# A change to a kernel

A Trainium2 kernel in raw Bass. Each change is traced through the code before it is run; then its result is given, and at the end why.

## The inputs

From the reference program:

~~~python
kernel_name = 'mk_conv_preact_d2_conv_nchw128_a2fc7b'
~~~

The reference program's inputs, by name, type and shape:

~~~text
x: float32 [16, 128, 64, 64]
L0_conv_w_conv: float32 [128, 128, 3, 3]
L0_conv_w_off: float32 [18, 128, 3, 3]
L0_conv_b_off: float32 [18]
L0_conv_w_mask: float32 [9, 128, 3, 3]
L0_conv_b_mask: float32 [9]
L1_conv_ln1_g: float32 [128]
L1_conv_ln1_b: float32 [128]
L1_conv_skip_scale: float32 [128]
L1_conv_skip_scale2: float32 [128]
L1_conv_ln2_g: float32 [128]
L1_conv_ln2_b: float32 [128]
L1_conv_in_proj_w: float32 [512, 128]
L1_conv_conv_w: float32 [256, 1, 3, 3]
L1_conv_conv_b: float32 [256]
L1_conv_x_proj_w: float32 [4, 40, 256]
L1_conv_dt_w: float32 [4, 256, 8]
L1_conv_dt_b: float32 [4, 256]
L1_conv_A_logs: float32 [1024, 16]
L1_conv_Ds: float32 [1024]
L1_conv_out_norm_g: float32 [256]
L1_conv_out_norm_b: float32 [256]
L1_conv_out_proj_w: float32 [128, 256]
L1_conv_cab_w1: float32 [42, 128, 3, 3]
L1_conv_cab_b1: float32 [42]
L1_conv_cab_w2: float32 [128, 42, 3, 3]
L1_conv_cab_b2: float32 [128]
L1_conv_ca_w1: float32 [4, 128, 1, 1]
L1_conv_ca_b1: float32 [4]
L1_conv_ca_w2: float32 [128, 4, 1, 1]
L1_conv_ca_b2: float32 [128]
~~~

## The kernel

This version passes the check below. Parts that the changes do not touch are left out, as marked.

~~~python
import numpy as np
from contextlib import ExitStack
import concourse.bass as bass
from concourse import mybir
from concourse.alu_op_type import AluOpType as ALU
F32 = mybir.dt.float32
I32 = mybir.dt.int32
ACT = mybir.ActivationFunctionType
AXIS = mybir.AxisListType
C = 128
H = W = 64
L = H * W
TAPS = 9
PH = H + 2
# ... lines 15 to 17 left out
TILE = 128
TILES = L // TILE
GT = 3
GROUPS = TAPS // GT
NOFF = 2 * TAPS + TAPS
ROW = 512
CH = L // ROW
# ... lines 25 to 27 left out
N = 16
R = 8
# ... lines 30 to 32 left out
CM = C // 3
HALF = 64
CM2 = HALF + CM
PAIRS = 6
OB = 32
OFFS = 3 * OB
CS = C // 30
PART = 512
PARTS = L // PART
# ... lines 42 to 46 left out
PACK = {}
def _pack(**widths):
    at = 0
    for name, width in widths.items():
        PACK[name] = (at, width)
        at += width
    return at
PACK_N = _pack(ident=128, group=128, woff=3 * OFFS, off_sum=NOFF, wconv=TAPS * C, in_proj=4 * C, proj_b=2 * PB, proj_c=2 * PC,
# ... lines 55 to 61 stand in the diff
        def sb(name, shape, dt=F32):
# ... lines 63 to 66 left out
        comb_dram = nc.dram_tensor("comb_dram", [C, TAPS * C], F32, kind="Internal").ap()
        pack = sb("pack", [128, PACK_N])
        def wt(name):
            at, width = PACK[name]
            return pack[:, at:at + width]
        ident = wt("ident")
        boff = sb("boff", [OFFS, 1])
# ... lines 74 to 90 left out
        pool_sum = sb("pool_sum", [128, CH + 2])
# ... lines 92 to 99 left out
        XS, PBC, ACC, SCR = 0, 2 * L, 4 * L, 6 * L
        arena = sb("arena", [128, SCR + (2 * 2 * 4 + 2) * PART])
        def carve(at, *shape):
            view = arena[0:shape[0], at:at + int(np.prod(shape[1:]))]
            if len(shape) == 3:
                view = view.rearrange("p (a b) -> p a b", a=shape[1])
            if len(shape) == 4:
                view = view.rearrange("p (a b c) -> p a b c", a=shape[1], b=shape[2])
            return view
# ... lines 109 to 113 left out
        step_x = carve(SCR + 16 * PART, 128, 2, PART)
        def bufs(par, j):
            s = scratch[:, 2 * par + j, :].rearrange("p (i n) -> p i n", i=4)
            return s[:, 0, :], s[:, 1, :], s[:, 2, :], s[:, 3, :], step_x[:, j, :]
# ... lines 118 to 152 stand in the diff
            gn_in gn_mean gn_scale xg_ready mean_done centred_ready square_ready var_done scale_ready scaled_ready
            ln_ready inner_done inner_ready projected_zero proj_done proj_ready taps_done inner2_ready pb_done pb_copied pc_done pc_copied bc_made acc_init
            z_done z_used soft_ready poly_ready step_ready flag_in flag_psum flag_set decay_ready decay_used
# ... lines 156 to 162 stand in the diff
                   "v": nc.vector.alloc_register("fast_v"), "pe": nc.tensor.alloc_register("fast_pe")}
        block = ctx.enter_context(nc.Block())
        padded_v = padded[:, :].rearrange("p (h w) -> p h w", h=PH)
        hidden_v = hidden.rearrange("p (h w) -> p h w", h=PH)
        projected_v = projected.rearrange("p (h w) -> p h w", h=PH)
        def wide(ap):
            return ap.rearrange("p (h w) -> p h w", w=W)
        def piece(ap, q):
            return ap[:, q * ROW:(q + 1) * ROW]
        def inner_rows(ap, q):
            return ap[:, 1 + 8 * q:9 + 8 * q, 1:1 + W]
        def tap_rows(ap, q, n):
            return ap[:, 8 * q + n // 3:8 * q + n // 3 + 8, n % 3:n % 3 + W]
        def part_of(ap, k, c):
            at = c if k < 2 else PARTS - 1 - c
# ... lines 178 to 187 left out
        def own_wait(engine):
            engine.sem_inc(S["waits_passed"], 1)
# ... lines 190 to 201 left out
        def walk_tiles(engine, tile):
            tile(0, 0, True)
            tile(1, 1, True)
            with engine.Fori(1, TILES // 2 - 1) as h:
                for par in range(2):
                    tile(2 * h + par, par, True)
            tile(TILES - 2, 0, True)
# ... lines 209 to 214 stand in the diff
                                (cab1b[:, :], cab1b_in), (ca1b[:, :], ca1b_in),
                                (decay[:, :, :].rearrange("p k n -> p (k n)"), logs_in),
# ... lines 217 to 226 stand in the diff
                sp.wait_ge(S["rows_ready"], (a + 1) * 16)
                own_wait(sp)
                sp.wait_ge(S["rows_zero"], a + 1)
                sp.wait_ge(S["tiles_done"], a + SEED["tiles_done"])
                own_wait(sp)
                for dy in range(2):
                    for dx in range(2):
# ... lines 234 to 240 stand in the diff
                own_wait(sp)
                sp.dma_start(one_image(x1_dram, b), image[:, :]).then_inc(S["x1_saved"], 16)
                sp.wait_ge(S["x1_saved"], (b + 1) * 16)
                own_wait(sp)
                if with_next:
                    sp.wait_ge(S["xg_ready"], b + 1)
                    own_wait(sp)
                    sp.dma_start(image[:, :], one_image(x_in, b + 1)).then_inc(S["x_again"], 16)
                sp.wait_ge(S["term_used"], (b + 1) * UNITS * 2 * N + SEED["term_used"])
                own_wait(sp)
                sp.wait_ge(S["step_ready"], (b + 1) * UNITS * 2)
                own_wait(sp)
# ... lines 253 to 278 stand in the diff
            act.wait_ge(S["logs_ready"], 1)
            act.activation(decay[:, :, :], decay[:, :, :], ACT.Exp).then_inc(S["init_done"], 1)
            def exp_and_log():
                own_wait(act)
                act.preload_act_table_set("natural_log_exp_and_others")
            def inv_sqrt(dst, src, bias, scale=1.0):
# ... lines 285 to 291 stand in the diff
                for q in range(H // 4):
                    act.wait_ge(S["trans_done"], a * 16 + q + 1)
# ... lines 294 to 307 stand in the diff
                tile = a * TILES + t
                act.wait_ge(S["t_done"], tile * GROUPS + m + 1 + SEED["t_done"])
                if m == 0:
                    act.wait_ge(S["conv_done"], tile + SEED["conv_done"])
                act.copy(samples_t[:, m * GT:(m + 1) * GT, :],
                         psum[:, T_BANK + m % 2, 0:GT * TILE].rearrange("p (n k) -> p n k", n=GT)).then_inc(S["t_used"], 1)
            def soft(b, k, c, par, j):
                unit = (b * K + k) * PARTS + c
                e, l, sq, r, u = bufs(par, j)
                bias = wt("dt_b")[:, 2 * k + j:2 * k + j + 1]
                act.wait_ge(S["z_done"], 2 * unit + j + 1)
                act.wait_ge(S["term_used"], 2 * N * (unit - 1) + SEED["term_used"])
                act.activation(e, psum[:, Z_BANK + j, :], ACT.Abs, bias=bias)
                act.activation(r, psum[:, Z_BANK + j, :], ACT.Relu, bias=bias).then_inc(S["z_used"], 1)
                act.drain()
                act.activation(e, e, ACT.Exp, scale=-1.0)
                act.drain()
# ... lines 325 to 335 stand in the diff
                            act.activation(squares[:, s % 2, :], piece(src, s), ACT.Square).then_inc(S["square_ready"], 1)
# ... lines 337 to 351 stand in the diff
                                   bias=wt("conv_b")[:, 1:2]).then_inc(S["inner2_ready"], 1)
                    act.wait_ge(S["inner_done"], b * CH + q + 1)
                    act.activation(piece(inner_x[:, 0, :], q), psum[:, 4 + q % 2, :], ACT.Silu,
                                   bias=wt("conv_b")[:, 0:1]).then_inc(S["inner_ready"], 1)
                for q in range(CH):
                    act.wait_ge(S["pb_done"], b * CH + q + 1)
                    act.copy(piece(proj_b, q), psum[0:PB, q % 2, :]).then_inc(S["pb_copied"], 1)
                    act.wait_ge(S["pc_done"], b * CH + q + 1)
                    act.copy(piece(proj_c[0:PC, :], q), psum[0:PC, 2 + q % 2, :]).then_inc(S["pc_copied"], 1)
# ... lines 361 to 405 left out
                for q in range(CH):
                    for j in range(2):
                        act.wait_ge(S["gate_done"], b * 2 * CH + 2 * q + j + 1)
                        act.activation(piece(gate[:, j, :], q), psum[:, 4 + 2 * (q % 2) + j, :], ACT.Silu).then_inc(S["gate_ready"], 1)
                exp_and_log()
                act.wait_ge(S["x1_loaded"], (b + 1) * 16)
                act.wait_ge(S["oscaled"], (b + 1) * CH)
                act.activation(mixed, x1, ACT.Identity, scale=gn[:, 4:5], bias=gn[:, 5:6]).then_inc(S["mixed_init"], 1)
                layer_norm(1, centred2, wt("ln2_b"))
                act.wait_ge(S["hidden_zero"], b + 1)
                for q in range(CH):
                    act.wait_ge(S["hidden_done"], b * CH + q + 1)
                    act.activation(inner_rows(hidden_v[0:CM, :, :], q), wide(psum[0:CM, q % 2, :]), ACT.Gelu, bias=cab1b[0:CM, 0:1])
                    act.activation(hidden_v[HALF:CM2, 1 + 8 * q:9 + 8 * q, 0:W], wide(psum[HALF:CM2, q % 2, :]), ACT.Gelu,
                                   bias=cab1b[HALF:CM2, 0:1]).then_inc(S["hidden_ready"], 1)
                for q in range(CH):
                    act.wait_ge(S["branch_done"], b * CH + q + 1)
                    act.activation(piece(branch, q), psum[:, 2 + q % 2, :], ACT.Identity, bias=wt("cab_b2"),
                                   accum_out=pool_sum[:, q:q + 1]).then_inc(S["branch_ready"], 1)
                act.wait_ge(S["sq_done"], b + 1)
# ... lines 426 to 433 stand in the diff
            walk_tiles(act, prologue_tile)
# ... lines 435 to 442 stand in the diff
        def _(pool):
# ... lines 444 to 447 left out
            for name, value in SEED.items():
                pool.sem_inc(S[name], value)
            pool.drain().then_inc(S["consts"], 1)
            def pre0(a):
                pool.memset(rows[:, 0:1, :], 0.0)
                pool.memset(rows[:, PH - 1:PH, :], 0.0).then_inc(S["rows_zero"], 1)
                pool.drain()
                pool.memset(wide(offsets_t[0:OB, :])[:, :, 0:1], 0.0)
                pool.drain()
                pool.memset(wide(offsets_t[2 * OB:3 * OB, :])[:, :, W - 1:W], 0.0).then_inc(S["offt_zero"], 1)
            def gather(a, t, par, m):
                if m == 0:
                    pool.wait_ge(S["index_now_set"], a * TILES + t + 1)
                    own_wait(pool)
                u = (par + m) % 2
                pool.wait_ge(S["t_done"], (a * TILES + t) * GROUPS + m - 1 + SEED["t_done"])
                own_wait(pool)
                for n in range(GT):
                    at = m * GT + n
                    pool.indirect_dma_start(gathered[:, u, n, :], None, table,
# ... lines 468 to 473 stand in the diff
                    gather(a, 0, 0, m)
# ... lines 475 to 479 left out
            def layer1(b, with_next):
                def unit_of(k, c, par, after):
# ... lines 482 to 493 left out
                    def sums(step, j):
                        e, l, sq, r, u = bufs(par, j)
                        pool.wait_ge(S["term_ready"], 2 * (unit * N + step) + j + 1 + SEED["term_ready"])
                        own_wait(pool)
                        to = part_of(acc[:, j, :], k, c)
                        pool.tensor_add(to, to, local(sq, k)).then_inc(S["term_used"], 1)
# ... lines 500 to 506 left out
                    with pool.Else():
# ... lines 508 to 518 stand in the diff
                    poly(b, 0, 0, 0, j)
                walk(pool, unit_of)
# ... lines 521 to 527 stand in the diff
                gather(0, t, par, 2)
# ... lines 529 to 534 left out
            prologue_tile(TILES - 2, 0)
            prologue_tile(TILES - 1, 1, False)
            if B > 1:
# ... lines 538 to 544 stand in the diff
            layer1(B - 1, False)
        @block.vector
        def _(v):
            v.wait_ge(S["consts"], 1)
            v.wait_ge(S["loaded"], 16 * 8)
            logs = decay[:, :, :].rearrange("p k n -> p (k n)")
            v.tensor_scalar(logs, logs, LOG_MAX, None, ALU.min).then_inc(S["logs_ready"], 1)
            v.tensor_mul(comb, comb, wt("in_proj")[:, 0:C].rearrange("p (o d) -> p o d", o=1)
                         .broadcast_to([128, TAPS, C])).then_inc(S["comb_made"], 1)
            v.wait_ge(S["init_done"], 1)
            v.tensor_scalar(logs, logs, -1.0, None, ALU.mult)
            v.tensor_reduce(d_sum[:, :], wt("d_skip").rearrange("p (k j) -> p j k", j=2), AXIS.X, ALU.add)
            v.drain()
# ... lines 558 to 564 stand in the diff
                v.drain()
                v.bn_aggr(to[:, 0:2], bn[:, :, :])
                v.drain()
                v.scalar_tensor_tensor(to[:, 1:2], to[:, 0:1], to[:, 0:1], to[:, 1:2], ALU.mult, ALU.add).then_inc(S[s_in], 1)
                v.wait_ge(S[s_mean], a + 1)
                v.tensor_copy(to[:, 0:2], psum[:, 7, 0:2])
                v.drain()
# ... lines 572 to 583 stand in the diff
                    pix = psum[:, u, 0:16 * NOFF].rearrange("p (t n) -> p t n", n=NOFF)
                    v.tensor_add(place[:, u * half:(u + 1) * half, :].rearrange("p (t n) a -> p t (n a)", n=TAPS),
                                 pix[:, :, 0:2 * TAPS],
                                 grid[:, 2 * u * half:2 * (u + 1) * half].rearrange("p (t n) -> p t n", n=2 * TAPS))
                    last = v.tensor_copy(mask[:, u * half:(u + 1) * half].rearrange("p (t n) -> p t n", n=TAPS),
                                         pix[:, :, 2 * TAPS:NOFF])
                last.then_inc(S["mask_in"], 1)
# ... lines 591 to 624 left out
                v.drain().then_inc(S["pre_done"], 2)
            def indices(t, par):
                v.tensor_copy(index_now[:, par, :], index[:, bass.ds(t * TAPS, TAPS)]).then_inc(S["index_now_set"], 1)
            def weigh(a, t, par, m):
                u = (par + m) % 2
                v.wait_ge(gather_done[u], 16 * GT * ((a * TILES + t - par) * GROUPS // 2 + (GROUPS * par + m) // 2 + 1))
# ... lines 631 to 634 left out
            def add_tile(a, t):
                tile = a * TILES + t
                v.wait_ge(S["conv_done"], tile + 1 + SEED["conv_done"])
                own_wait(v)
# ... lines 639 to 645 stand in the diff
                v.drain()
                v.scalar_tensor_tensor(gn[:, 5:6], gn[:, 0:1], -1.0, gn[:, 4:5], ALU.mult, ALU.mult)
                def layer_norm(which, src, dst, g):
                    base = b * 2 * CH + which * CH
                    for s in range(CH + 1):
                        if s < CH:
                            v.wait_ge(S["mean_done"], base + s + 1)
                            v.tensor_sub(piece(dst, s), piece(src, s), psum[:, s % 2, :]).then_inc(S["centred_ready"], 1)
                        if s >= 1:
                            v.wait_ge(S["scale_ready"], base + s)
# ... lines 656 to 661 stand in the diff
                        v.wait_ge(S["inner2_ready"], b * CH + q - 1)
                    to = wide(tap_sum[:, q % 2, :])
                    v.tensor_scalar(to, tap_rows(projected_v, q, 0), wt("depthwise")[:, 0:1], None, ALU.mult)
# ... lines 665 to 668 left out
                for q in range(CH):
                    v.wait_ge(S["pc_copied"], b * CH + q + 1)
                    v.tensor_mul(piece(proj_c[PC:2 * PC, :], q), piece(proj_c[0:PC, :], q), piece(proj_b[0:PC, :], q)).then_inc(S["bc_made"], 1)
                for j in range(2):
                    v.tensor_scalar(acc[:, j, :], inner_x[:, j, :], d_sum[:, j:j + 1], None, ALU.mult).then_inc(S["acc_init"], 1)
                def unit_of(k, c, par, after):
# ... lines 675 to 700 left out
                    def scans(step, n):
                        at = unit * N + step
# ... lines 703 to 765 left out
                    v.drain().then_inc(S["tiles_done"], 1)
# ... lines 767 to 780 left out
                for q in range(CH):
                    v.wait_ge(S["gate_ready"], 2 * (b * CH + q + 1))
                    for j in range(2):
                        last = v.scalar_tensor_tensor(piece(acc[:, j, :], q), piece(acc[:, j, :], q), wt("out_b")[:, j:j + 1],
                                                      piece(gate[:, j, :], q), ALU.add, ALU.mult)
# ... lines 786 to 792 stand in the diff
                v.wait_ge(S["branch_ready"], (b + 1) * CH)
# ... lines 794 to 802 stand in the diff
                    indices(t + 1, 1 - par)
# ... lines 804 to 809 left out
            add_tile(0, TILES - 1)
# ... lines 811 to 824 stand in the diff
                for q in range(H // 4):
                    if q >= 2:
                        pe.wait_ge(S["rows_ready"], a * 16 + q - 1)
                    for r in range(4):
# ... lines 829 to 841 stand in the diff
                        own_wait(pe)
                    last = pe.matmul(psum[:, t // 16, (t % 16) * NOFF:(t % 16 + 1) * NOFF], offsets_t[:, t * TILE:(t + 1) * TILE],
# ... lines 844 to 850 stand in the diff
                own_wait(pe)
                pe.wait_ge(S["t_used"], group - (m > 0) + SEED["t_used"])
                own_wait(pe)
                for n in range(GT):
                    for q in range(CORNERS):
                        last = pe.matmul(psum[:, T_BANK + m % 2, n * TILE:(n + 1) * TILE],
                                         gathered[:, (par + m) % 2, n, q * C:(q + 1) * C], ident,
                                         start=q == 0, stop=q == CORNERS - 1)
                last.then_inc(S["t_done"], 1)
            def convolve(a, t):
                tile = a * TILES + t
                pe.wait_ge(S["t_used"], (tile + 1) * GROUPS + SEED["t_used"])
                pe.wait_ge(S["image_done"], tile + SEED["image_done"])
# ... lines 864 to 867 left out
            def step_sizes(b, k, c):
                unit = (b * K + k) * PARTS + c
                for j in range(2):
                    pe.wait_ge(S["z_used"], 2 * unit + j - 1 + SEED["z_used"])
                    own_wait(pe)
# ... lines 873 to 881 stand in the diff
                        if s < CH:
                            if s >= 2:
                                pe.wait_ge(S["centred_ready"], base + s - 1)
                            pe.matmul(psum[:, s % 2, :], mean_c[:, :], piece(src, s), start=True, stop=True).then_inc(S["mean_done"], 1)
                        if s >= 1:
                            pe.wait_ge(S["square_ready"], base + s)
# ... lines 888 to 907 stand in the diff
                    if q >= 2:
                        pe.wait_ge(S["pb_copied"], b * CH + q - 1)
                    for j in range(2):
                        last = pe.matmul(psum[0:PB, q % 2, :], wt("proj_b")[:, j * PB:(j + 1) * PB], piece(inner_x[:, j, :], q), start=j == 0, stop=j == 1)
# ... lines 912 to 919 left out
                def unit_of(k, c, par, after):
# ... lines 921 to 923 left out
                    def spread_b(step, n):
                        pe.wait_ge(S["b_used"], unit * N + step + SEED["b_used"])
# ... lines 926 to 938 left out
                    pe.wait_ge(S["term_ready"], 2 * unit * N + SEED["term_ready"])
# ... lines 940 to 944 left out
                    if with_next and not is_(t, 0):
                        pe.wait_ge(S["image_done"], (b + 1) * TILES + t + SEED["image_done"])
# ... lines 947 to 949 left out
                        last = pe.matmul(psum[0:1, V_BANK, 0:1], one[:, 0:1], fast[:, j:j + 1], start=j == 0, stop=j == 1)
# ... lines 951 to 956 stand in the diff
# ... lines 957 to 959 left out
                    with pe.Else():
# ... lines 961 to 968 stand in the diff
                    pe.wait_ge(S["flag_set"], (b + 1) * UNITS)
                    own_wait(pe)
                    convolve(b + 1, TILES - 1)
                pe.wait_ge(S["term_used"], 2 * (b + 1) * UNITS * N + SEED["term_used"])
# ... lines 973 to 1005 left out
                for q in range(CH):
                    pe.wait_ge(S["ln_ready"], (2 * b + 1) * CH + min(q + 2, CH))
# ... lines 1008 to 1013 left out
                for q in range(CH):
# ... lines 1015 to 1017 left out
                    for n in range(PAIRS):
                        last = pe.matmul(psum[:, 2 + q % 2, :], cab2[:, n * C:(n + 1) * C], tap_rows(hidden_v, q, n // 2 * 3 + n % 2 * 2),
                                         start=n == 0, stop=n == PAIRS - 1)
                    last.then_inc(S["branch_done"], 1)
                pe.wait_ge(S["branch_sum"], b + 1)
# ... lines 1023 to 1029 stand in the diff
                    convolve(0, t - 1)
                turn(0, t, par, 1)
                turn(0, t, par, 2)
            walk_tiles(pe, prologue_tile)
# ... lines 1034 to 1041 stand in the diff
    a = {k: np.asarray(v) for k, v in i.items()}
# ... lines 1043 to 1045 left out
    woff = np.zeros((C, 3, 3, OB), np.float32)
# ... lines 1047 to 1076 left out
    cab1 = np.zeros((C, TAPS, CM2), np.float32)
# ... lines 1078 to 1080 left out
    cab2 = np.zeros((CM2, 3, 2, C), np.float32)
# ... lines 1082 to 1086 left out
    grid = np.stack([2 * t + p // W + n // 3, p % W + n % 3], -1).astype(np.float32).reshape(TILE, -1)
    boff = np.zeros((OFFS, 1), np.float32)
# ... lines 1089 to 1094 left out
def kernel(**inputs):
# ... lines 1096 to 1099 left out
    B = arrays["x"].shape[0]
# ... lines 1101 to 1105 left out
~~~

## The check

Each version is built for the chip and then run in the instruction-level simulator with its race detector on. The run must end, and the outputs must be finite and agree with the reference within bounds. A version can fail by a data race, a semaphore race, a deadlock, NaN or inf, wrong values, a read of memory that it has not written, or a refusal by the build. The simulator fills memory that was never written with NaN and refuses most reads of bytes that still belong to an earlier tile.

## Change 1, to the kernel above

~~~diff
--- before.py
+++ after.py
@@ -55,7 +55,7 @@
                out_proj=2 * C, ca1=CS, depthwise=TAPS, fast_rows=K, dt_b=K * 2, d_skip=K * 2,
                conv_b=2, out_g=2, out_b=2, ln1_g=1, ln1_b=1, ln2_g=1, ln2_b=1, skip=1, skip2=1, cab_b2=1, ca_b2=1)
 SEED = dict(z_used=2, b_used=1, c_used=1, term_used=2 * N + 1, term_ready=1, t_done=2, t_used=1, conv_done=1, image_done=1,
-            post_done=1, tiles_done=1)
+            oproj_done=1, tiles_done=1)
 def build(nc, B, x_in, pack_in, grid_in, boff_in, convw_in, logs_in, dtw_in, cab1_in, cab2_in, ca2_in, cab1b_in, ca1b_in, out):
     ctx = ExitStack()
     with ctx:
@@ -118,35 +118,35 @@
         rows = carve(XS, PH, PH, C)
         offsets_t = carve(PBC + L, OFFS, L)
         x_tmp = carve(ACC, 128, L)
-        place = carve(ACC + L, 128, TILES * TAPS, 2)
-        cell = carve(ACC + L + 576, 128, TILES * TAPS, 2)
-        above = carve(ACC + L + 1152, 128, TILES * TAPS, 2)
-        dist = carve(ACC + L + 1728, 128, 2, TILES * TAPS, 2)
+        place = carve(SCR + 3168, 128, TILES * TAPS, 2)
+        cell = carve(SCR + 3744, 128, TILES * TAPS, 2)
+        above = carve(SCR + 4320, 128, TILES * TAPS, 2)
+        dist = carve(SCR + 4896, 128, 2, TILES * TAPS, 2)
         hat = carve(SCR, 128, 2, TILES * TAPS, 2)
         mask = carve(SCR + 1152, 128, TILES * TAPS)
         ymask = carve(SCR + 1440, 128, 2, TILES * TAPS)
-        grid = carve(SCR + 2016, 128, TILES * TAPS * 2)
+        grid = carve(SCR + 16 * PART, 128, TILES * TAPS * 2)
         cell_i = carve(SCR + 2592, 128, TILES * TAPS * 2).bitcast(I32).rearrange("p (t a) -> p t a", a=2)
         normed = carve(ACC, 128, L)
         centred = carve(ACC + L, 128, L)
-        comb = carve(SCR, 128, TAPS, C)
+        comb = carve(ACC, 128, TAPS, C)
         projected = carve(PBC + 512, 128, PH * PH)
-        tap_sum = carve(SCR + 2304, 128, 2, ROW)
+        tap_sum = carve(ACC + TAPS * C, 128, 2, ROW)
         squares = carve(SCR + 6144, 128, 2, ROW)
         scales = carve(SCR + 7168, 128, 2, ROW)
-        cab2 = carve(XS, CM2, PAIRS * C)
-        cab1 = carve(XS + PAIRS * C, 128, TAPS * CM2)
+        cab2 = carve(SCR + L, CM2, PAIRS * C)
+        cab1 = carve(SCR + L + PAIRS * C, 128, TAPS * CM2)
         x1 = carve(XS + L, 128, L)
         gate = carve(PBC, 128, 2, L)
         squares2 = carve(SCR, 128, 2, 2, ROW)
         mixed = carve(SCR, 128, L)
         centred2 = carve(ACC + L, 128, L)
         hidden = carve(PBC, CM2, PH * PH)
-        branch = carve(PBC + PH * PH, 128, L)
+        branch = carve(XS, 128, L)
         psum = ctx.enter_context(nc.psum_tensor("psum", [128, 8, ROW], F32))
         B_BANK, C_BANK, BC_BANK, Z_BANK, T_BANK, V_BANK = 0, 1, 2, 3, 5, 7
-        names = """consts loaded logs_ready init_done comb_made comb_kept comb_loaded waits_passed
-            x_loaded x_again x1_saved x1_loaded cab_loaded saved
+        names = """consts loaded logs_ready init_done comb_made stored comb_loaded waits_passed
+            x_loaded x_again x1_saved x1_loaded cab_loaded
             stat_in group_mean norm_ready pad_ready trans_done rows_ready rows_zero table_ready
             offt_done offt_zero offt_ready off_ready mask_in mask_exp index_now_set pre_done
             weighted t_done t_used conv_done image_done tiles_done
@@ -156,7 +156,7 @@
             b_done b_used c_done c_used bc_done term_ready term_used
             omean_done ocentred osquare ovar_done oscale oscaled gate_done gate_ready gated oproj_done mixed_init
             mixed_ready hidden_zero hidden_done hidden_ready branch_done branch_ready branch_sum sq_done sq_ready
-            se_done se_ready post_done""".split()
+            se_done se_ready x1_added""".split()
         S = {n: ctx.enter_context(nc.semaphore(n)) for n in names}
         gather_done = [ctx.enter_context(nc.semaphore(f"gather_done_{u}")) for u in range(2)]
         flag_of = {"act": nc.scalar.alloc_register("fast_act"), "pool": nc.gpsimd.alloc_register("fast_pool"),
@@ -209,6 +209,8 @@
             tile(TILES - 1, 1, False)
         def is_(t, number):
             return isinstance(t, int) and t == number
+        def one_image(dram, a):
+            return dram[bass.ds(a, 1), :, :].rearrange("b p l -> (b p) l")
         @block.sync
         def _(sp):
             for here, there in ((pack[:, :], pack_in), (boff[:, :], boff_in), (dtw[:, :], dtw_in), (ca2[:, :], ca2_in),
@@ -217,10 +219,8 @@
                                 (comb.rearrange("p t d -> p (t d)"), convw_in.broadcast_to([128, TAPS * C]))):
                 sp.dma_start(here, there).then_inc(S["loaded"], 16)
             sp.wait_ge(S["comb_made"], 1)
-            sp.dma_start(comb_dram, comb.rearrange("p t d -> p (t d)")).then_inc(S["comb_kept"], 16)
-            sp.wait_ge(S["comb_kept"], 16)
-            def one_image(dram, a):
-                return dram[bass.ds(a, 1), :, :].rearrange("b p l -> (b p) l")
+            sp.dma_start(comb_dram, comb.rearrange("p t d -> p (t d)")).then_inc(S["stored"], 16)
+            sp.wait_ge(S["stored"], 16)
             def pre0(a):
                 sp.dma_start(x_tmp, one_image(x_in, a)).then_inc(S["x_loaded"], 16)
                 sp.dma_start(grid, grid_in).then_inc(S["x_loaded"], 16)
@@ -234,7 +234,7 @@
                         sp.dma_start(table_v[:, :, 2 * dy + dx, :],
                                      rows[dx:dx + TY, dy:dy + TY, :]).then_inc(S["table_ready"], 16)
             def layer1(b, with_next):
-                sp.wait_ge(S["pre_done"], (b + 2 if with_next else b + 1) * 2)
+                sp.wait_ge(S["scaled_ready"], b * 2 * CH + CH)
                 own_wait(sp)
                 sp.dma_start(comb.rearrange("p t d -> p (t d)"), comb_dram).then_inc(S["comb_loaded"], 16)
                 sp.wait_ge(S["tiles_done"], b + 1 + SEED["tiles_done"])
@@ -253,26 +253,20 @@
                 sp.dma_start(x1, one_image(x1_dram, b)).then_inc(S["x1_loaded"], 16)
                 sp.dma_start(cab1, cab1_in).then_inc(S["cab_loaded"], 16)
                 sp.dma_start(cab2, cab2_in).then_inc(S["cab_loaded"], 16)
-                sp.wait_ge(S["se_ready"], 2 * b + 2)
-                own_wait(sp)
-                sp.dma_start(one_image(out, b), x1).then_inc(S["saved"], 16)
-                sp.wait_ge(S["saved"], (b + 1) * 16)
-                sp.sem_inc(S["post_done"], 1)
             pre0(0)
             sp.dma_start(image[:, :], one_image(x_in, 0)).then_inc(S["x_again"], 16)
             if B > 1:
                 with sp.Fori(0, B - 1) as b:
                     sp.wait_ge(S["pre_done"], 2 * (b + 1))
                     own_wait(sp)
-                    sp.wait_ge(S["post_done"], b + SEED["post_done"])
+                    sp.wait_ge(S["oproj_done"], b * CH + SEED["oproj_done"])
                     own_wait(sp)
                     pre0(b + 1)
                     layer1(b, True)
             layer1(B - 1, False)
-            sp.wait_ge(S["saved"], B * 16)
             sp.wait_ge(S["x1_saved"], B * 16)
             sp.wait_ge(S["table_ready"], B * 64)
-            sp.wait_ge(S["comb_kept"], 16)
+            sp.wait_ge(S["stored"], 16 * (B + 1))
         @block.scalar
         def _(act):
             act.wait_ge(S["consts"], 1)
@@ -285,7 +279,7 @@
                 act.activation(dst, src, ACT.Ln, bias=bias, scale=scale)
                 act.drain()
                 return act.activation(dst, dst, ACT.Exp, scale=-0.5)
-            def pre0(a):
+            def pixel_rows(a):
                 exp_and_log()
                 act.wait_ge(S["stat_in"], 2 * a + 2)
                 inv_sqrt(stat[:, 3:4], stat[:, 1:2], eps[:, 0:1]).then_inc(S["norm_ready"], 1)
@@ -294,14 +288,15 @@
                     act.copy(rows[:, 1 + 4 * q:5 + 4 * q, :],
                              psum[0:PH, 2 + q % 2, :].rearrange("p (r k) -> p r k", r=4)).then_inc(S["rows_ready"], 1)
                 act.wait_ge(S["offt_zero"], a + 1)
-                for q in range(CH):
-                    act.wait_ge(S["offt_done"], a * CH + q + 1)
-                    for i in range(3):
-                        at = slice(i * OB, (i + 1) * OB)
-                        to, of = (slice(1, W), slice(0, W), slice(0, W - 1))[i], (slice(0, W - 1), slice(0, W), slice(1, W))[i]
-                        last = act.activation(wide(piece(offsets_t[at, :], q))[:, :, to], wide(psum[at, 4 + q % 2, :])[:, :, of],
-                                              ACT.Identity, bias=boff[at, 0:1])
-                    last.then_inc(S["offt_ready"], 1)
+            def offsets(a, q):
+                act.wait_ge(S["offt_done"], a * CH + q + 1)
+                for i in range(3):
+                    at = slice(i * OB, (i + 1) * OB)
+                    to, of = (slice(1, W), slice(0, W), slice(0, W - 1))[i], (slice(0, W - 1), slice(0, W), slice(1, W))[i]
+                    last = act.activation(wide(piece(offsets_t[at, :], q))[:, :, to], wide(psum[at, 4 + q % 2, :])[:, :, of],
+                                          ACT.Identity, bias=boff[at, 0:1])
+                last.then_inc(S["offt_ready"], 1)
+            def mask_exp(a):
                 act.wait_ge(S["mask_in"], a + 1)
                 act.activation(mask, mask, ACT.Exp, scale=-1.0).then_inc(S["mask_exp"], 1)
             def evacuate(a, t, m):
@@ -325,11 +320,18 @@
                 act.activation(l, e, ACT.Ln, bias=one[:, 0:1])
                 act.activation(sq, e, ACT.Square, scale=float(0.5 ** 0.5)).then_inc(S["soft_ready"], 1)
             def layer1(b, with_next):
-                exp_and_log()
+                if with_next:
+                    pixel_rows(b + 1)
+                else:
+                    exp_and_log()
                 act.wait_ge(S["gn_in"], 2 * b + 2)
                 inv_sqrt(gn[:, 3:4], gn[:, 1:2], eps[:, 0:1]).then_inc(S["gn_scale"], 1)
                 def layer_norm(which, src, bias):
                     base = b * 2 * CH + which * CH
+                    def into_padded(q):
+                        act.wait_ge(S["scaled_ready"], base + q + 1)
+                        act.activation(inner_rows(padded_v, q), wide(piece(src, q)), ACT.Identity,
+                                       bias=bias).then_inc(S["ln_ready"], 1)
                     for s in range(CH + 2):
                         if s < CH:
                             act.wait_ge(S["centred_ready"], base + s + 1)
@@ -337,15 +339,22 @@
                         if 1 <= s <= CH:
                             act.wait_ge(S["var_done"], base + s)
                             inv_sqrt(scales[:, (s - 1) % 2, :], psum[:, 2 + (s - 1) % 2, :], eps[:, 0:1]).then_inc(S["scale_ready"], 1)
-                        if s >= 2:
-                            act.wait_ge(S["scaled_ready"], base + s - 1)
-                            act.activation(inner_rows(padded_v, s - 2), wide(piece(src, s - 2)), ACT.Identity,
-                                           bias=bias).then_inc(S["ln_ready"], 1)
+                        if which == 0 and with_next and s < CH:
+                            offsets(b + 1, s)
+                        if which == 1 and s >= 2:
+                            into_padded(s - 2)
+                    if which == 0:
+                        for q in range(CH):
+                            into_padded(q)
                 layer_norm(0, centred, wt("ln1_b"))
+                if with_next:
+                    mask_exp(b + 1)
                 act.wait_ge(S["projected_zero"], b + 1)
                 for q in range(CH):
                     act.wait_ge(S["proj_done"], b * CH + q + 1)
                     act.copy(inner_rows(projected_v, q), wide(psum[:, 6 + q % 2, :])).then_inc(S["proj_ready"], 1)
+                if with_next:
+                    act.wait_ge(S["table_ready"], (b + 2) * 64)
                 for q in range(CH):
                     act.wait_ge(S["taps_done"], b * CH + q + 1)
                     act.activation(piece(inner_x[:, 1, :], q), tap_sum[:, q % 2, :], ACT.Silu,
@@ -426,8 +435,13 @@
                 act.activation(squeezed[:, :], psum[0:CS, 7, 0:1], ACT.Relu, bias=ca1b[:, 0:1]).then_inc(S["sq_ready"], 1)
                 act.wait_ge(S["se_done"], b + 1)
                 act.activation(pool_sum[:, CH + 1:CH + 2], psum[:, 6, 0:1], ACT.Sigmoid, bias=wt("ca_b2")).then_inc(S["se_ready"], 1)
-            pre0(0)
-            exp_and_log()
+                act.wait_ge(S["x1_added"], b + 1)
+                own_wait(act)
+                act.dma_start(one_image(out, b), x1).then_inc(S["stored"], 16)
+            pixel_rows(0)
+            for q in range(CH):
+                offsets(0, q)
+            mask_exp(0)
             def prologue_tile(t, par, more):
                 for m in range(GROUPS):
                     evacuate(0, t, m)
@@ -435,8 +449,7 @@
             if B > 1:
                 with act.Fori(0, B - 1) as b:
                     act.wait_ge(S["table_ready"], (b + 1) * 64)
-                    act.wait_ge(S["post_done"], b + SEED["post_done"])
-                    pre0(b + 1)
+                    act.wait_ge(S["stored"], 16 * (b + 1))
                     layer1(b, True)
             layer1(B - 1, False)
         @block.gpsimd
@@ -468,6 +481,8 @@
                                             bass.IndirectOffsetOnAxis(ap=index_now[:, par, at:at + 1], axis=0)
                                             ).then_inc(gather_done[u], 16)
             def first_gathers(a):
+                pool.wait_ge(S["pre_done"], 2 * (a + 1))
+                own_wait(pool)
                 pool.wait_ge(S["table_ready"], (a + 1) * 64)
                 own_wait(pool)
                 for m in range(2):
@@ -508,11 +523,14 @@
                         with pool.Fori(1, N) as n:
                             for j in range(2):
                                 sums(n, j)
-                pool.wait_ge(S["pre_done"], (b + 2 if with_next else b + 1) * 2)
+                pool.wait_ge(S["off_ready"], (b + 2 if with_next else b + 1) * 2)
                 own_wait(pool)
-                pool.wait_ge(S["post_done"], b + SEED["post_done"])
+                pool.wait_ge(S["stored"], 16 * (b + 1))
                 own_wait(pool)
-                pool.memset(projected, 0.0).then_inc(S["projected_zero"], 1)
+                for edge in (projected_v[:, 0:1, :], projected_v[:, PH - 1:PH, :], projected_v[:, :, 0:1]):
+                    pool.memset(edge, 0.0)
+                    pool.drain()
+                pool.memset(projected_v[:, :, PH - 1:PH], 0.0).then_inc(S["projected_zero"], 1)
                 if with_next:
                     first_gathers(b + 1)
                 for j in range(2):
@@ -521,7 +539,7 @@
                 pool.wait_ge(S["gated"], (b + 1) * CH)
                 own_wait(pool)
                 pool.memset(hidden, 0.0).then_inc(S["hidden_zero"], 1)
-            pool.wait_ge(S["comb_kept"], 16)
+            pool.wait_ge(S["stored"], 16)
             pre0(0)
             first_gathers(0)
             def prologue_tile(t, par, more=True):
@@ -538,7 +556,7 @@
                 with pool.Fori(0, B - 1) as b:
                     pool.wait_ge(S["table_ready"], (b + 1) * 64)
                     own_wait(pool)
-                    pool.wait_ge(S["post_done"], b + SEED["post_done"])
+                    pool.wait_ge(S["stored"], 16 * (b + 1))
                     own_wait(pool)
                     pre0(b + 1)
                     layer1(b, True)
@@ -558,7 +576,7 @@
             v.tensor_reduce(decay_max[:, :], decay[:, :, 1:N], AXIS.X, ALU.max)
             v.drain()
             v.tensor_scalar(decay_max[:, :], decay_max[:, :], -1.0e30, None, ALU.max)
-            v.wait_ge(S["comb_kept"], 16)
+            v.wait_ge(S["stored"], 16)
             def group_norm(src, to, a, s_in, s_mean):
                 for q in range(CH):
                     v.bn_stats(bn[:, q, :], piece(src, q))
@@ -572,12 +590,13 @@
                 v.scalar_tensor_tensor(to[:, 2:3], to[:, 0:1], -1.0, to[:, 0:1], ALU.mult, ALU.mult)
                 v.drain()
                 v.tensor_add(to[:, 1:2], to[:, 1:2], to[:, 2:3]).then_inc(S[s_in], 1)
-            def pre0(a):
+            def norm0(a):
                 v.wait_ge(S["x_loaded"], 32 * (a + 1))
                 group_norm(x_tmp, stat, a, "stat_in", "group_mean")
                 v.wait_ge(S["norm_ready"], a + 1)
                 v.tensor_scalar(padded_v[:, 1:1 + H, 1:1 + W], wide(x_tmp), stat[:, 0:1], stat[:, 3:4],
                                 ALU.subtract, ALU.mult).then_inc(S["pad_ready"], 1)
+            def places(a):
                 half = TILES * TAPS // 2
                 for u in range(2):
                     v.wait_ge(S["off_ready"], 2 * a + u + 1)
@@ -639,7 +658,10 @@
                 at = bass.ds(t * TILE, TILE)
                 v.tensor_add(image[:, at], image[:, at], psum[:, V_BANK, 0:TILE]).then_inc(S["image_done"], 1)
             def layer1(b, with_next):
+                if with_next:
+                    norm0(b + 1)
                 group_norm(image, gn, b, "gn_in", "gn_mean")
+                v.drain()
                 v.wait_ge(S["gn_scale"], b + 1)
                 v.tensor_scalar(normed, image[:, :], gn[:, 0:1], gn[:, 3:4], ALU.subtract, ALU.mult).then_inc(S["xg_ready"], 1)
                 v.tensor_mul(gn[:, 4:5], gn[:, 3:4], wt("skip"))
@@ -656,6 +678,8 @@
                             v.scalar_tensor_tensor(piece(dst, s - 1), piece(dst, s - 1), g, scales[:, (s - 1) % 2, :],
                                                    ALU.mult, ALU.mult).then_inc(S["scaled_ready"], 1)
                 layer_norm(0, normed, centred, wt("ln1_g"))
+                if with_next:
+                    places(b + 1)
                 for q in range(CH):
                     v.wait_ge(S["proj_ready"], b * CH + min(q + 2, CH))
                     if q >= 2:
@@ -786,7 +810,7 @@
                     last.then_inc(S["gated"], 1)
                 v.wait_ge(S["mixed_init"], b + 1)
                 for q in range(CH):
-                    v.wait_ge(S["oproj_done"], b * CH + q + 1)
+                    v.wait_ge(S["oproj_done"], b * CH + q + 1 + SEED["oproj_done"])
                     v.tensor_add(piece(mixed, q), piece(mixed, q), psum[:, 6 + q % 2, :]).then_inc(S["mixed_ready"], 1)
                 layer_norm(1, mixed, centred2, wt("ln2_g"))
                 v.scalar_tensor_tensor(x1, mixed, wt("skip2"), x1, ALU.mult, ALU.add)
@@ -794,9 +818,10 @@
                 v.tensor_reduce(pool_sum[:, CH:CH + 1], pool_sum[:, 0:CH], AXIS.X, ALU.add)
                 v.drain()
                 v.tensor_scalar(pool_sum[:, CH:CH + 1], pool_sum[:, CH:CH + 1], 1.0 / L, None, ALU.mult).then_inc(S["branch_sum"], 1)
-                v.wait_ge(S["se_ready"], 2 * b + 1)
-                v.scalar_tensor_tensor(x1, branch, pool_sum[:, CH + 1:CH + 2], x1, ALU.mult, ALU.add).then_inc(S["se_ready"], 1)
-            pre0(0)
+                v.wait_ge(S["se_ready"], b + 1)
+                v.scalar_tensor_tensor(x1, branch, pool_sum[:, CH + 1:CH + 2], x1, ALU.mult, ALU.add).then_inc(S["x1_added"], 1)
+            norm0(0)
+            places(0)
             v.wait_ge(S["x_again"], 16)
             def prologue_tile(t, par, more):
                 if more:
@@ -811,14 +836,13 @@
             v.drain().then_inc(S["tiles_done"], 1)
             if B > 1:
                 with v.Fori(0, B - 1) as b:
-                    pre0(b + 1)
                     layer1(b, True)
             layer1(B - 1, False)
         @block.tensor
         def _(pe):
             pe.wait_ge(S["loaded"], 16 * 8)
             pe.wait_ge(S["consts"], 1)
-            def pre0(a):
+            def pixel_rows(a):
                 pe.wait_ge(S["stat_in"], 2 * a + 1)
                 pe.matmul(psum[:, 7, 0:2], wt("group"), stat[:, 0:2], start=True, stop=True).then_inc(S["group_mean"], 1)
                 pe.wait_ge(S["pad_ready"], a + 1)
@@ -829,13 +853,14 @@
                         y = 1 + 4 * q + r
                         last = pe.transpose(psum[0:PH, 2 + q % 2, r * C:(r + 1) * C], padded[:, y * PH:(y + 1) * PH], ident)
                     last.then_inc(S["trans_done"], 1)
-                for q in range(CH):
-                    if q >= 2:
-                        pe.wait_ge(S["offt_ready"], a * CH + q - 1)
-                    for y in range(3):
-                        last = pe.matmul(psum[0:OFFS, 4 + q % 2, :], wt("woff")[:, y * OFFS:(y + 1) * OFFS],
-                                         tap_rows(padded_v, q, 3 * y + 1), start=y == 0, stop=y == 2)
-                    last.then_inc(S["offt_done"], 1)
+            def offsets(a, q):
+                if q >= 2:
+                    pe.wait_ge(S["offt_ready"], a * CH + q - 1)
+                for y in range(3):
+                    last = pe.matmul(psum[0:OFFS, 4 + q % 2, :], wt("woff")[:, y * OFFS:(y + 1) * OFFS],
+                                     tap_rows(padded_v, q, 3 * y + 1), start=y == 0, stop=y == 2)
+                last.then_inc(S["offt_done"], 1)
+            def offset_pixels(a):
                 for t in range(TILES):
                     if t % 4 == 0:
                         pe.wait_ge(S["offt_ready"], a * CH + t // 4 + 1)
@@ -844,7 +869,6 @@
                                      wt("off_sum")[0:OFFS, :], start=True, stop=True)
                     if t % 16 == 15:
                         last.then_inc(S["off_ready"], 1)
-                pe.wait_ge(S["mask_in"], a + 1)
             def turn(a, t, par, m):
                 group = (a * TILES + t) * GROUPS + m
                 pe.wait_ge(S["weighted"], group + 1)
@@ -873,9 +897,13 @@
                     pe.matmul(psum[:, Z_BANK + j, :], dtw[:, k * DI + j * C:k * DI + (j + 1) * C],
                               part_of(proj_b, k, c), start=True, stop=True).then_inc(S["z_done"], 1)
             def layer1(b, with_next):
+                if with_next:
+                    pixel_rows(b + 1)
                 pe.wait_ge(S["gn_in"], 2 * b + 1)
                 pe.matmul(psum[:, 7, 0:2], wt("group"), gn[:, 0:2], start=True, stop=True).then_inc(S["gn_mean"], 1)
                 pe.wait_ge(S["xg_ready"], b + 1)
+                if with_next:
+                    pe.wait_ge(S["rows_ready"], (b + 2) * 16)
                 def layer_norm(which, src):
                     base = b * 2 * CH + which * CH
                     for s in range(CH + 1):
@@ -888,20 +916,28 @@
                             if s >= 3:
                                 pe.wait_ge(S["scale_ready"], base + s - 2)
                             pe.matmul(psum[:, 2 + (s - 1) % 2, :], mean_c[:, :], squares[:, (s - 1) % 2, :], start=True, stop=True).then_inc(S["var_done"], 1)
+                        if which == 0 and with_next and s < CH:
+                            offsets(b + 1, s)
                 layer_norm(0, normed)
-                pe.wait_ge(S["comb_loaded"], (b + 1) * 16)
+                if with_next:
+                    pe.wait_ge(S["centred_ready"], b * 2 * CH + CH)
+                    own_wait(pe)
+                    offset_pixels(b + 1)
                 for q in range(CH):
                     pe.wait_ge(S["ln_ready"], b * 2 * CH + q + 1)
                     if q >= 2:
                         pe.wait_ge(S["proj_ready"], b * CH + q - 1)
                     pe.matmul(psum[:, 6 + q % 2, :], wt("in_proj")[:, C:2 * C], inner_rows(padded_v, q),
                               start=True, stop=True).then_inc(S["proj_done"], 1)
+                pe.wait_ge(S["comb_loaded"], (b + 1) * 16)
                 for q in range(CH):
                     if q >= 2:
                         pe.wait_ge(S["inner_ready"], b * CH + q - 1)
                     for n in range(TAPS):
                         last = pe.matmul(psum[:, 4 + q % 2, :], comb[:, n, :], tap_rows(padded_v, q, n), start=n == 0, stop=n == TAPS - 1)
                     last.then_inc(S["inner_done"], 1)
+                if with_next:
+                    pe.wait_ge(S["mask_in"], b + 2)
                 for q in range(CH):
                     pe.wait_ge(S["inner_ready"], b * CH + q + 1)
                     pe.wait_ge(S["inner2_ready"], b * CH + q + 1)
@@ -951,6 +987,7 @@
                     last.then_inc(S["flag_psum"], 1)
                     if with_next:
                         turn(b + 1, t, par, 1)
+                        turn(b + 1, t, par, 2)
                     pe.wait_ge(S["flag_set"], unit + 1)
                     own_wait(pe)
                     pe.load(flag_of["pe"], fast_i[0:1, par:par + 1])
@@ -961,8 +998,6 @@
                         for n in range(1, N):
                             spread_b(n, n)
                             spread_c(n, n)
-                    if with_next:
-                        turn(b + 1, t, par, 2)
                 step_sizes(b, 0, 0)
                 walk(pe, unit_of)
                 if with_next:
@@ -1023,7 +1058,11 @@
                 pe.matmul(psum[0:CS, 7, 0:1], wt("ca1"), pool_sum[:, CH:CH + 1], start=True, stop=True).then_inc(S["sq_done"], 1)
                 pe.wait_ge(S["sq_ready"], b + 1)
                 pe.matmul(psum[:, 6, 0:1], ca2[:, :], squeezed[:, :], start=True, stop=True).then_inc(S["se_done"], 1)
-            pre0(0)
+            pixel_rows(0)
+            for q in range(CH):
+                offsets(0, q)
+            offset_pixels(0)
+            pe.wait_ge(S["mask_in"], 1)
             def prologue_tile(t, par, more):
                 turn(0, t, par, 0)
                 if not is_(t, 0):
@@ -1034,8 +1073,7 @@
             convolve(0, TILES - 1)
             if B > 1:
                 with pe.Fori(0, B - 1) as b:
-                    pe.wait_ge(S["post_done"], b + SEED["post_done"])
-                    pre0(b + 1)
+                    pe.wait_ge(S["stored"], 16 * (b + 1))
                     layer1(b, True)
             layer1(B - 1, False)
 def layout(i):
~~~

### Trace

1. Inventory, in diff order.
   - SEED: `post_done` becomes `oproj_done`.
   - Carves: place, cell, above, dist go to SCR+3168..6048; grid to SCR+8192; comb to ACC; tap_sum to ACC+1152; cab2/cab1 to SCR+4096..5818; branch to XS.
   - Names: `stored`, `x1_added` in; `comb_kept`, `saved`, `post_done` out.
   - SP: comb reload waits `scaled_ready`; the output DMA leaves; next x_tmp/grid load waits `oproj_done`.
   - ACT: pre0 split; offsets interleaved in layer norm 0; into_padded after it; `table_ready` wait; ACT stores the output.
   - Pool: pre_done wait in first_gathers; projected edges only, after `off_ready`.
   - DVE: norm0 and places inside layer1; one drain.
   - PE: pixel_rows, offsets, offset_pixels inside layer1 (banks 2/3, 4/5, 0/1); turn 2 before the flag wait.

2. Space, with L=4096 and arena end SCR+9216. hat 0..1152, mask ..1440, ymask ..2016, cell_i 2592..3168, place ..3744, cell ..4320, above ..4896, dist ..6048, squares 6144..7168, scales ..8192, grid 8192..8768. All are disjoint and inside. cab2 is 4096..4864 and cab1, 9*106=954 words, ends at 5818; mixed ends at 4096. Growth is none.

3. Does comb at ACC destroy normed? The reload waits `scaled_ready >= b*2*CH + CH`. The eighth scaling follows all eight subs on DVE and each sub followed its `mean_done`, so both readers of normed are finished. tap_sum is ACC+1152..2176, beside comb. acc init overwrites both, after `pc_copied` reaches (b+1)*8; ACT copies pc only after all inner pieces, so PE has read comb and ACT tap_sum.

4. Can the early x_tmp load hit acc? SP waits `b*CH + 1`: b=0 takes 1 from the seed; b=1 takes 9, the seed and eight oproj matmul groups. These read acc after `gated`. The later centred2 sits at ACC+L, outside x_tmp. The old branch ended at PBC+8452, past ACC; at XS it does not. Grid lands on step_x, idle after the scan. DVE adds the seed in its `oproj_done` wait. The omitted lines hide any other wait of that name.

5. rows spans XS..XS+8448, over branch, x1 and 256 words of PBC. ACT rows copies for b+1 wait `stored >= 16*(b+1)`: comb gives 16, outputs 0..b-1 give 16b. Exact. In the last layer ACT has no such wait, but inner_x writes follow `projected_zero`, which Pool raises after its own `stored` wait. With a next image, inner_x overwrites rows only after `table_ready >= (b+2)*64`.

6. projected is PBC+512..4868 and offsets_t starts at PBC+4096. Pool waits `off_ready >= (b+2)*2`, after the last pixel matmul. Four edge memsets cover the rim and the 64x64 interior comes from `inner_rows(projected_v, q)`, so no byte read is stale. rows stops at PBC+256.

7. padded: DVE writes it for b+1 after `se_ready` of the previous layer, so PE's last convolution is done. PE transposes and offsets read it; ACT into_padded runs after the loop in which it waited `offt_done` for all eight q. Ordered.

8. Are scales overwritten early now that scaled_ready is not waited in loop 0? At s ACT writes slot (s-1)%2, last read for piece s-3. It waited `centred_ready` base+s+1; the DVE sub(s) follows that scaling in program order, and the Trainium skill's "VectorE: DVE Perf Modes" has a later unheld op starting early, while "TensorE: Matmul & The Clock Gate" calls the DVE queue strict FIFO. DVE has passed the `scale_ready` wait between that scaling and the sub. At s=8, centred count 8 already follows scaling of piece 5. Closed by that chain.

9. PSUM. Banks 2/3: PE waits rows_ready (b+2)*16 before var. Banks 0/1: it waits `centred_ready` base+8 before offset_pixels, and `mask_in >= b+2` before pb matmuls. Banks 4/5: offset_pixels at t=28 has waited offt_ready for q=7, before the inner convolution. Bank 7: gn_mean follows gn_in, after DVE copied the stat mean.

10. Hang in layer norm 0? s=0: mean0, offsets0; sub0; square0; ACT offsets0. s=1: mean1, square_ready 1, var1, offsets1. s=2: PE needs centred 1, square 2, offt_ready 1, all present. s=3: centred 2, square 3, which needs sub2, after scale 1. s=8: var only. No cycle. pixel_rows: PE needs stat_in from norm0, ACT needs stat_in 2a+2 and Pool's offt_zero, and Pool waits only older stores. SP tables need tiles_done b+2, already there.

11. Scratch after places: ACT soft writes hat's bytes once z_done rises; that needs proj_b, then inner2_ready, then taps_done, which DVE issues after places and its drain with `pre_done`. Pool poly follows first_gathers, which now waits `2 * (a + 1)`, so grid is read before step_x is written.

12. `stored` has two producers. SP's comb store is waited by DVE and Pool before any image work; each ACT store follows `x1_added`, after Pool's wait for the previous one. The end wait 16*(B+1) counts all. No ambiguous threshold.

13. turn 2 now precedes PE's n>=1 spreads. It needs `weighted` for m=2 and the m=0 evacuation. If DVE weighs m=2 after its scans, this closes a cycle; those DVE lines are left out. Pool's printed unit ends with its Else, so its gathers stand before it, which fits an early weigh without proving it. t_used for the bank needs only m=0's evacuation.

14. Forecast: the printed lines show no unclosed overlap or wait. The riskiest new access is ACT's scales write without a scaled_ready wait, closed by `centred_ready`; the remaining doubt is a hang at the moved turn 2. A pass is expected.

Verdict before the run: it passes the check (chance of passing: 77 in 100).

### Result

The version passed the check.

## Why change 1 passed

A near version failed with a data race:

~~~text
RaceCondition: Single-core race (core 0)
WRITE(arena) without proper synchronization with prior op READ(arena) that updates table_ready to 80, but this WRITE only waited on table_ready >= 64. The prior op is SDMA packets on HWDGE queue of SP (qSPDynamicHW) engines 0,1,2,3,4,5,6,7,8,9,10,11,12 (#18 on engine 0).
Prior Instruction I-107 :  SP DMACopy out=[dt.float32@cell_table_set:[[512, 65], [33280, 65], [1, 128]]] in=[dt.float32@arena_set:[[33792, 65], [128, 65], [1, 128]]] queue=qSPDynamicHW mode=Copy oob_is_err=True cce_op=AluOpType.bypass single_packet=False ant_dge_precooked=True  update:S[table_ready]+=16
[cut]
~~~

From that version to this one:

~~~diff
--- before.py
+++ after.py
@@ -354,4 +354,6 @@
                     act.wait_ge(S["proj_done"], b * CH + q + 1)
                     act.copy(inner_rows(projected_v, q), wide(psum[:, 6 + q % 2, :])).then_inc(S["proj_ready"], 1)
+                if with_next:
+                    act.wait_ge(S["table_ready"], (b + 2) * 64)
                 for q in range(CH):
                     act.wait_ge(S["taps_done"], b * CH + q + 1)
@@ -660,6 +662,6 @@
                     norm0(b + 1)
                 group_norm(image, gn, b, "gn_in", "gn_mean")
+                v.drain()
                 v.wait_ge(S["gn_scale"], b + 1)
-                v.drain()
                 v.tensor_scalar(normed, image[:, :], gn[:, 0:1], gn[:, 3:4], ALU.subtract, ALU.mult).then_inc(S["xg_ready"], 1)
                 v.tensor_mul(gn[:, 4:5], gn[:, 3:4], wt("skip"))
@@ -986,4 +988,5 @@
                     if with_next:
                         turn(b + 1, t, par, 1)
+                        turn(b + 1, t, par, 2)
                     pe.wait_ge(S["flag_set"], unit + 1)
                     own_wait(pe)
@@ -996,6 +999,4 @@
                             spread_b(n, n)
                             spread_c(n, n)
-                    if with_next:
-                        turn(b + 1, t, par, 2)
                 step_sizes(b, 0, 0)
                 walk(pe, unit_of)
~~~

The easiest place to break is the reuse of XS. SP's table DMAs for image b+1 read `rows`, and `inner_x`, which step 5 of the trace places on the same bytes, is then rewritten by ACT.

The near version lacks `act.wait_ge(S["table_ready"], (b + 2) * 64)`. Its message shows the DMA read that raises `table_ready` to 80, that is 64 + 16, the first of the next image's four. The later arena write had waited only for 64, the value of ACT's loop-top wait `(b + 1) * 64` at b=0. The writer is cut; likely it is the first Silu into `inner_x[:, 1, :]`, which needs only `taps_done`. With the added wait, b=0 needs 128, so all four reads are over.

In the kernel before the change, PE waited `comb_loaded` before the projection matmuls, so `taps_done` and both `inner_x` halves came after a comb load issued behind the table DMAs on SP's queue. The Trainium skill's "DMA: Bandwidth & Descriptors" says a later completion on one engine's queue means that earlier descriptors have finished reading. A 65-partition DMA uses 13 engines, as the message shows, and the 128-partition comb load uses 16. The change moves that wait behind the projection, so the tap path escapes it.

The deciding rule, from the message and the code: an overwrite by a compute instruction must wait for the full count of the DMAs that read the bytes, or for another completion that proves those reads over, as the comb load's did before the change.

On a chip. No chip run of this version is shown, and a pass in the simulator leaves that open.

The trace in hindsight. The forecast was right. Step 5 decided it: "inner_x overwrites rows only after `table_ready >= (b+2)*64`", though it did not say that the moved `comb_loaded` wait made this line necessary. Step 10 is false in "Pool waits only older stores": Pool's loop also has `pool.wait_ge(S["table_ready"], (b + 1) * 64)`, a count reached by the previous image's tables, so no cycle follows. Step 13 rested on left-out DVE lines about when m=2 is weighed; the pass settles that the moved turn 2 does not hang in the simulator. Step 4's doubt over hidden waits on `oproj_done` is settled in the same way.

To carry over. When a wait on a later DMA of the same queue is moved past a consumer chain, check each overwrite that it also protected from earlier DMA reads; here the tap path needed its own full-count `table_ready` wait.
